# A change to a kernel

A Trainium2 kernel in Tile for eight cores. Each change is traced through the code before it is run; then its result is given, and at the end why.

## The inputs

From the reference program:

~~~python
kernel_name = 'mk_conv_preact_d2_conv_nchw768_9aa759'
~~~

The reference program's inputs, by name, type and shape, before any split over the cores:

~~~text
x: bfloat16 [2, 768, 64, 64]
L0_conv_in_proj_w: bfloat16 [1536, 768]
L0_conv_conv_w: bfloat16 [1536, 1, 3, 3]
L0_conv_conv_b: bfloat16 [1536]
L0_conv_x_proj_w: bfloat16 [56, 1536]
L0_conv_dt_w: bfloat16 [1, 1536, 48]
L0_conv_dt_b: bfloat16 [1, 1536]
L0_conv_A_log: bfloat16 [1, 1536, 4]
L0_conv_D_param: bfloat16 [1, 1536]
L0_conv_ln_g: bfloat16 [1536]
L0_conv_ln_b: bfloat16 [1536]
L0_conv_out_proj_w: bfloat16 [768, 1536]
L1_conv_w1: bfloat16 [2, 32, 24, 96]
L1_conv_b1: bfloat16 [2, 32, 96]
L1_conv_w2: bfloat16 [2, 32, 96, 24]
L1_conv_b2: bfloat16 [2, 32, 24]
~~~

## The kernel

This version passes the check below. Parts that the changes do not touch are left out, as marked.

~~~python
import contextlib
import math
import ml_dtypes
import numpy as np
import concourse.bass as bass
from concourse import mybir
from concourse.kernels.custom_comms import mesh
from concourse.libnrt import PhysicalAddress
from concourse.replica_groups import get_dma_mask_from_physical, logical_to_physical_core_id
F32 = mybir.dt.float32
BF = mybir.dt.bfloat16
ACT = mybir.ActivationFunctionType
OP = mybir.AluOpType
GROUPS = [list(range(8))]
PSUM = bass.MemoryType.PSUM
DRAM = bass.MemoryType.DRAM
NCH = 4
CT = 1024
LAM = 0.01
def input_shard_spec():
    q = ("core_b", "hbm")
    a = ("core_a", "core_b", "hbm")
    return {
        "L0_conv_in_proj_w": (q, None),
        "L0_conv_conv_w": (q, None, None, None),
        "L0_conv_conv_b": (q,),
        "L0_conv_x_proj_w": (None, q),
        "L0_conv_dt_w": (None, q, None),
# ... lines 29 to 34 stand in the diff
        "L1_conv_b2": (None, a, None),
    }
def _routes(arm):
    r = arm.logical % 8
    phys = [logical_to_physical_core_id(arm.logical - r + k, arm.node_id_4) for k in range(8)]
    masks = [get_dma_mask_from_physical(p, phys[0]) for p in phys]
    return r, PhysicalAddress.from_phys(phys[0], node_id=arm.node_id_4), masks
def _send_to_rank0(tc, cc, recv, dst, src, final):
    for arm in tc.SwitchCoreId([mybir.EngineType.Pool, mybir.EngineType.SP]):
        r, to, masks = _routes(arm)
        if r:
# ... lines 46 to 92 left out
def kernel(tc, ins, outs):
# ... lines 94 to 103 left out
    g3b_d = nc.inline_tensor(np.stack([g3[:, cm], g3[:, 48 + cm]], 1).copy(), name="gn2_sum_b")
    idf_d = nc.inline_tensor(np.eye(128, dtype=np.float32), name="ident_f")
    xv = ins["x"].rearrange("b (k p) h w -> p (b k) (h w)", p=128)
    es = contextlib.ExitStack()
    with es:
        per = es.enter_context(tc.tile_pool(name="per", bufs=1))
# ... lines 110 to 113 left out
        idb = T("id")
# ... lines 115 to 121 left out
        oc = per.tile([128, 128], BF, name="oc")
# ... lines 123 to 125 left out
        nc.vector.memset(oc[:], 1.0 / 128.0)
        def l1_weights():
            w1v, w2v, b1v = ins["L1_conv_w1"], ins["L1_conv_w2"], ins["L1_conv_b1"]
            nc.sync.dma_start(out=g3t[:], in_=g3b_d[:, :, :])
            nc.sync.dma_start(out=idf2[:], in_=idf_d[0:96, 0:96])
            b2v = ins["L1_conv_b2"].rearrange("(o a) g c -> o (a g c)", o=1)
            nc.sync.dma_start(out=b2t[:], in_=b2v.to_broadcast([128, 192]))
            for r in range(2):
                for hf in range(2):
                    for g2 in range(2):
                        g = hf * 2 + g2
                        for o in range(2):
                            nc.sync.dma_start(out=W1[r * 64 + g2 * 24:r * 64 + g2 * 24 + 24, hf, o * 192 + g2 * 96:o * 192 + g2 * 96 + 96], in_=w1v[r, g])
                        f0 = r * 192 + g2 * 96
                        for mt in range(3):
                            lo, hi = max(f0, mt * 128), min(f0 + 96, mt * 128 + 128)
                            if lo < hi:
                                nc.sync.dma_start(out=B1b[lo - mt * 128:hi - mt * 128, hf * 3 + mt:hf * 3 + mt + 1], in_=b1v[r, g, lo - f0:hi - f0].unsqueeze(1))
                                for o in range(2):
                                    nc.sync.dma_start(out=W2[lo - mt * 128:hi - mt * 128, hf, mt, o * 48 + g2 * 24:o * 48 + g2 * 24 + 24], in_=w2v[r, g, lo - f0:hi - f0, :])
        def l1_weights2():
            nc.vector.tensor_scalar(W1[64:128, :, 0:192], W1[64:128, :, 0:192], -1.0, None, OP.mult)
            nc.vector.tensor_scalar(W2[64:128, :, 1, 0:48], W2[64:128, :, 1, 0:48], -1.0, None, OP.mult)
            nc.vector.tensor_scalar(W2[:, :, 2, 0:48], W2[:, :, 2, 0:48], -1.0, None, OP.mult)
# ... lines 150 to 152 left out
        def rsqrt(a):
            nc.gpsimd.tensor_scalar(a, a, 1e-5, None, OP.add)
            nc.gpsimd.tensor_tensor(a, a, mh[0:a.shape[0], 0:a.shape[1]], OP.pow)
        def layer0():
            l0 = contextlib.ExitStack()
            with l0:
                wp = l0.enter_context(tc.tile_pool(name="wp", bufs=1))
                psm = l0.enter_context(tc.tile_pool(name="psm", bufs=3, space=PSUM))
                ps1 = l0.enter_context(tc.tile_pool(name="ps1", bufs=1, space=PSUM))
                drp = l0.enter_context(tc.tile_pool(name="drp", bufs=2, space=DRAM))
                a2 = l0.enter_context(tc.tile_pool(name="a2", bufs=2))
                a1 = l0.enter_context(tc.tile_pool(name="a1", bufs=1))
                def mmtile():
                    return psm.tile([128, 512], F32, name="mm")
# ... lines 167 to 174 stand in the diff
                mr = wp.tile([128, 6, 2], F32, name="mr")
                idf = wp.tile([128, 128], F32, name="idf")
                dg = wp.tile([128, 54, 64], BF, name="dg")
                dgD = wp.tile([128, 3, 128], BF, name="dgD")
                car = wp.tile([128, 3, 4], BF, name="car")
                pv = wp.tile([128, 3, 7], BF, name="pv")
                pf = wp.tile([128, 3, 7], F32, name="pf")
                An = wp.tile([128, 3, 4], F32, name="An")
                convw = wp.tile([128, 6, 9], BF, name="convw")
                on = wp.tile([128, 128], BF, name="on")
                nc.gpsimd.memset(car[:], 0.0)
                nc.gpsimd.memset(on[:], 1.0)
                E_ = mybir.EngineType
                ORD = {E_.PE, E_.Activation, E_.DVE, E_.Pool}
                xtiles = {}
                def load_x(c):
                    xb = []
                    for i in range(2):
                        xb.append(a2.tile([128, 6, 512], BF, name="xb"))
                        rb = 2 * c + i
                        nc.sync.dma_start(out=xb[i][:], in_=xv[:, bass.ds(bsel * 6, 6), rb * 512:(rb + 1) * 512])
                    xh = None
                    if c < NCH - 1:
                        xh = a2.tile([128, 6, 64], BF, name="xh")
                        nc.sync.dma_start(out=xh[:], in_=xv[:, bass.ds(bsel * 6, 6), (c + 1) * CT:(c + 1) * CT + 64])
                    return xb, xh
                def in_begin(c):
                    xs = a2.tile([128, 6, 10, 66], BF, name="xs")
                    xtiles[c] = xs
                    nc.gpsimd.memset(xs[:, :, :, 0:1], 0.0)
                    nc.gpsimd.memset(xs[:, :, :, 65:66], 0.0)
                    if c == 0:
                        nc.gpsimd.memset(xs[0:64, :, 0, :], 0.0)
                    if c == NCH - 1:
                        nc.gpsimd.memset(xs[64:128, :, 9, :], 0.0)
                def in_tile(c, t, xb):
                    xs = xtiles[c]
                    p = mmtile()
                    for kt in range(6):
                        for i in range(2):
                            nc.tensor.matmul(p[64 * i:64 * i + 64, :], Wi[:, kt, t * 64:(t + 1) * 64], xb[i][:, kt, :], start=(kt == 0), stop=(kt == 5), tile_position=(0, 64 * i))
                    nc.scalar.activation(xs[:, t, 1:9, 1:65], p[:].rearrange("p (a b) -> p a b", a=8), ACT.Identity, bias=nb[:, t:t + 1])
                def in_halo(c, xh):
                    xs = xtiles[c]
                    p = smtile()
# ... lines 220 to 226 stand in the diff
                    nc.sync.dma_start(out=xs[0:64, a:b, 9, 1:65], in_=xs[64:128, a:b, 1, 1:65])
                    if c > 0:
# ... lines 229 to 259 stand in the diff
                    for t in range(3):
                        for hf in range(2):
                            nc.tensor.matmul(p[64 * hf:64 * hf + 64, :], xpT[:, t, :], u[:, t, hf * 512:(hf + 1) * 512], start=(t == 0), stop=(t == 2), tile_position=(0, 64 * hf))
                    return p
                def gather(p):
                    xp = a1.tile([128, 512], BF, name="xp")
                    nc.vector.tensor_copy(xp[:], p[:])
                    ag = a1.tile([128, 8, 512], BF, name="ag")
                    mesh.tile_mesh_allgather_device(tc, ag[:], xp[:], "R p c -> S p R c", replica_groups=GROUPS)
                    return ag
# ... lines 270 to 277 stand in the diff
                    for bb, lo, hi in ((0, 0, 2048), (1, 1024, 4096), (0, 2048, 4096), (1, 0, 1024)):
                        nc.sync.dma_start(out=xst[:, bb, lo:hi], in_=xcv[bass.ds(pid * 96, 96), bb, lo:hi])
                    gst = st0.tile([96, 96], F32, name="gst")
                    nc.sync.dma_start(out=gst[:], in_=g3_d[:, :])
                    wi = st0.tile([128, 3, 768], BF, name="wi")
                    nc.sync.dma_start(out=wi[:], in_=ins["L0_conv_in_proj_w"].rearrange("(t p) k -> p t k", p=128))
                    nc.sync.dma_start(out=tab[:], in_=tab_d[:, :])
                    for i in range(2):
                        nc.sync.dma_start(out=convw[i * 64:i * 64 + 64], in_=ins["L0_conv_conv_w"].rearrange("(t p) o a b -> p t (o a b)", p=64))
                    x0 = load_x(0)
                    xpw = st0.tile([56, 384], BF, name="xpw")
                    nc.sync.dma_start(out=xpw[:], in_=ins["L0_conv_x_proj_w"][:, :])
                    dtw = st0.tile([128, 3, 48], BF, name="dtw")
                    nc.sync.dma_start(out=dtw[:], in_=ins["L0_conv_dt_w"].rearrange("o (t p) r -> p (o t) r", p=128))
                    nc.sync.dma_start(out=pv[:, :, 0], in_=ins["L0_conv_conv_b"].rearrange("(t p) -> p t", p=128))
                    nc.sync.dma_start(out=pv[:, :, 1], in_=ins["L0_conv_dt_b"].rearrange("o (t p) -> p (o t)", p=128))
                    nc.sync.dma_start(out=pv[:, :, 2], in_=ins["L0_conv_D_param"].rearrange("o (t p) -> p (o t)", p=128))
                    nc.sync.dma_start(out=pv[:, :, 3:7], in_=ins["L0_conv_A_log"].rearrange("o (t p) n -> p (o t) n", p=128))
                    nc.sync.dma_start(out=idf[:], in_=idf_d[:, :])
                    sc = st0.tile([96, 2, 2], F32, name="sc")
                    junk = st0.tile([96, 3072], BF, name="junk")
                    acc = st0.tile([96, 2], F32, name="acc")
                    nc.scalar.activation(junk[:], xst[:, 1, 1024:4096], ACT.Identity, accum_out=acc[:, 0:1])
                    nc.scalar.activation(junk[:], xst[:, 1, 1024:4096], ACT.Square, accum_out=acc[:, 1:2])
                    st = st0.tile([96, 10, 6], F32, name="bst")
# ... lines 303 to 306 left out
                    m2 = st0.tile([96, 2], F32, name="m2")
                    nc.vector.tensor_tensor(m2[:], sc[:, :, 0], sc[:, :, 0], OP.mult)
                    nc.vector.tensor_tensor(sc[:, :, 1], sc[:, :, 1], m2[:], OP.add)
                    nc.vector.tensor_scalar(acc[:], acc[:], 1.0 / 4096.0, None, OP.mult)
                    nc.vector.scalar_tensor_tensor(sc[:, 1, :], sc[:, 1, :], 0.25, acc[:], OP.mult, OP.add)
                    gp = smtile()
                    nc.tensor.matmul(gp[0:96, 0:4], gst[:], sc[:].rearrange("p a b -> p (a b)"), start=True, stop=True)
                    gs = st0.tile([96, 2, 2], F32, name="gs")
                    nc.vector.tensor_scalar(gs[:].rearrange("p a b -> p (a b)"), gp[0:96, 0:4], 4096.0, None, OP.mult)
                    gm = st0.tile([96, 2], F32, name="gm")
                    nc.vector.tensor_tensor(gm[:], gs[:, :, 0], gs[:, :, 0], OP.mult)
                    nc.vector.tensor_tensor(gs[:, :, 1], gs[:, :, 1], gm[:], OP.subtract)
                    rsqrt(gs[:, :, 1])
                    gall = drp.tile([8, 96, 4], F32, name="gall")
# ... lines 321 to 334 stand in the diff
                    wr = st0.tile([128, 6, 384], BF, name="wr")
                    for kt in range(6):
                        p = psm.tile([128, 384], BF, name="mm")
                        for t in range(3):
                            nc.tensor.transpose(p[:, t * 128:(t + 1) * 128], wi[:, t, kt * 128:(kt + 1) * 128], idb)
                        nc.vector.tensor_copy(wr[:, kt, :], p[:])
                    id64 = T("id64")
                    nc.vector.tensor_tensor(dg[:], id64.unsqueeze(1).to_broadcast([128, 54, 64]), convw[:].rearrange("p a b -> p (a b)").unsqueeze(2).to_broadcast([128, 54, 64]), OP.mult)
                    p = psm.tile([128, 3, 56], BF, name="mm")
                    for t in range(3):
                        nc.tensor.transpose(p[:, t, :], xpw[:, t * 128:(t + 1) * 128], idb[0:56, 0:56])
                    nc.gpsimd.memset(xpT[:], 0.0)
                    nc.vector.tensor_copy(xpT[:, :, 0:56], p[:])
                    p = psm.tile([48, 3, 128], BF, name="mm")
                    for t in range(3):
                        nc.tensor.transpose(p[:, t, :], dtw[:, t, :], idb)
                    nc.gpsimd.memset(dtT[:], 0.0)
                    for i in range(2):
                        nc.vector.tensor_copy(dtT[i * 64:i * 64 + 48], p[:])
                    for t in range(3):
# ... lines 355 to 376 stand in the diff
                        nc.vector.tensor_copy(mhl[:, :, 0], mr[:, :, 0])
                        nc.vector.tensor_tensor(mhl[:, :, 1], mr[:, :, 0], mhl[:, :, 0], OP.subtract)
                        nbp = ps1.tile([128, 512], F32, name="yp0")
                        for t in range(6):
                            for kt in range(6):
                                for i in range(2):
                                    nc.tensor.matmul(nbp[64 * i:64 * i + 64, 2 * t:2 * t + 2], Wi[:, kt, t * 64:(t + 1) * 64], mhl[:, kt, :], start=(kt == 0), stop=(kt == 5), tile_position=(0, 64 * i))
# ... lines 384 to 390 stand in the diff
                        for t in range(4, 6):
# ... lines 392 to 411 stand in the diff
                d5 = l0.enter_context(tc.tile_pool(name="d5", bufs=4, reuse_waits="tile"))
                def summ(ag):
                    p = smtile()
                    for j in range(4):
                        nc.tensor.matmul(p[:], idb, ag[:, bass.ds(bsel * 4 + j, 1), :], start=(j == 0), stop=(j == 3))
                    xd = d1.tile([128, 512], BF, name="xd")
                    nc.vector.tensor_copy(xd[:], p[:])
                    bcd = drp.tile([8, CT], BF, name="bcd")
                    for hf in range(2):
                        nc.sync.dma_start(out=bcd[:, hf * 512:(hf + 1) * 512], in_=xd[64 * hf + 48:64 * hf + 56, :])
                    bc = d2.tile([128, 8, CT], BF, name="bc")
# ... lines 423 to 435 stand in the diff
                def step(K):
                    c, t, n = K // 12, (K % 12) // 4, K % 4
                    if n == 0:
                        dus[0] = d1.tile([128, CT], BF, name="du")
                        nc.vector.tensor_tensor(dus[0][:], DE[c][:, t, :], U[c][:, t, :], OP.mult)
                    db = d1.tile([128, CT], BF, name="db")
                    nc.vector.tensor_tensor(db[:], dus[0][:], BC[c][:, n, :], OP.mult)
                    h = d2.tile([128, CT], BF, name="h")
                    nc.vector.tensor_tensor_scan(h[:], dAs.pop(K)[:], db[:], 0.0 if c == 0 else car[:, t, n:n + 1], OP.mult, OP.add)
                    if c < LAST:
                        nc.gpsimd.tensor_copy(car[:, t, n:n + 1], h[:, CT - 1:CT])
                    hc = d5.tile([128, CT], BF, name="hc")
                    hcs[K] = hc
                    (nc.vector if K >= 12 * NCH - 2 else nc.gpsimd).tensor_tensor(hc[:], h[:], BC[c][:, 4 + n, :], OP.mult)
                def expo(K):
                    c, t, n = K // 12, (K % 12) // 4, K % 4
                    dAs[K] = d3.tile([128, CT], F32, name="dA")
                    nc.scalar.activation(dAs[K][:], DE[c][:, t, :], ACT.Exp, scale=An[:, t, n:n + 1])
                def ysum(K):
                    c, t, n = K // 12, (K % 12) // 4, K % 4
                    if t == 0 and n == 0:
                        YS[c] = d1.tile([128, 8, 3, 128] if c < LAST else [128, 3, 8, 128], BF, name="ys")
                    if n == 0:
                        yps[0] = [ps1.tile([128, 512], F32, name="yp%d" % hf) for hf in range(2)]
                        for hf in range(2):
                            nc.tensor.matmul(yps[0][hf][:], dgD[:, t, :], U[c][:, t, hf * 512:(hf + 1) * 512], start=True, stop=False)
                    hc = hcs.pop(K)
                    for hf in range(2):
                        nc.tensor.matmul(yps[0][hf][:], idb, hc[:, hf * 512:(hf + 1) * 512], start=False, stop=(n == 3))
                    if n == 3:
                        for hf in range(2):
                            dst = YS[c][:, hf * 4:hf * 4 + 4, t, :] if c < LAST else YS[c][:, t, hf * 4:hf * 4 + 4, :]
                            nc.scalar.copy(dst, yps[0][hf][:].rearrange("p (a b) -> p a b", a=4))
                def exch(c):
                    YR[c] = dl.tile([128, 8, 384], BF, name="yr")
                    mesh.tile_mesh_alltoall_device(tc, YR[c][:], YS[c][:].rearrange("p s t f -> p s (t f)"), replica_groups=GROUPS)
                def exch_t(c, t):
                    if t == 0:
                        yl = a1.tile([128, 8, 512], BF, name="ag")
                        YR[c] = yl[:].rearrange("p a b -> p (a b)")[:, 0:3072].rearrange("p (t s f) -> p t s f", t=3, s=8)
                    mesh.tile_mesh_alltoall_device(tc, YR[c][:, t], YS[c][:, t], replica_groups=GROUPS)
                XR = {}
                def xrload(c):
                    XR[c] = dl.tile([128, 2, 6, 128], BF, name="xr")
                    for bb in range(2):
                        nc.sync.dma_start(out=XR[c][:, bb], in_=xv[:, bb * 6:bb * 6 + 6, bass.ds(pid * 128 + c * CT, 128)])
                def resid(c):
                    XT[c] = dl.tile([128, 2, 768], BF, name="xtb")
# ... lines 484 to 490 stand in the diff
                OA = {}
                def opm(c, bb, kts):
                    if (c, bb) not in OA:
                        if c == LAST and bb == 1:
                            OA[c, bb] = [mmtile()[:], mmtile()[:]]
                        else:
                            o2 = ps1.tile([128, 2, 512], F32, name="oA")
                            OA[c, bb] = [o2[:, 0, :], o2[:, 1, :]]
                    A0, A1 = OA[c, bb]
                    for kt in kts:
# ... lines 501 to 531 stand in the diff
                        nc.gpsimd.tensor_tensor(x1[:], XA[0][:], XT[c][:, bb, :], OP.add)
                    else:
# ... lines 534 to 540 stand in the diff
                    for K in range(3):
                        expo(K)
                    for t in range(4, 6):
# ... lines 544 to 551 stand in the diff
                    return g
                def mids(c):
# ... lines 554 to 594 stand in the diff
                at(B + 12, lambda: xrload(LAST))
                at(B + 13, lambda: resid(LAST))
                with tc.manual_schedule(engines=ORD):
                    N = 12 * NCH
                    nxt = 3
                    for K in range(N + 3):
                        if 2 <= K < N + 2:
# ... lines 602 to 608 stand in the diff
                            nxt += 1
                    for bb in range(2):
                        opm(LAST, bb, [0, 3, 6, 9, 1, 4, 7, 10, 2, 5, 8, 11])
                        ostat(LAST, bb)
                        oscale(LAST, bb)
                        osend(LAST, bb)
        layer0()
        with tc.tile_pool(name="l1a", bufs=1) as la, tc.tile_pool(name="l1b", bufs=2) as lb, \
                tc.tile_pool(name="l1h", bufs=2) as lh, tc.tile_pool(name="l1d", bufs=1, space=DRAM) as ld, contextlib.ExitStack() as lx, \
                tc.tile_pool(name="l1p", bufs=2, space=PSUM) as lp, tc.tile_pool(name="l1q", bufs=4, space=PSUM) as lq:
            def pt():
# ... lines 620 to 625 left out
            cc = lx.enter_context(tc.collective(replica_groups=GROUPS, shared_outs=[a[:] for a in als], sems=8))
            turn = [0]
            def evac(o, i):
                turn[0] ^= 1
                if turn[0]:
                    nc.scalar.copy(o, i)
# ... lines 632 to 635 left out
            def l1(bb):
                Y = lb.tile([96, 64, 64], BF, name="Y")
                gr = pq()
                for g in range(4):
                    p = pt()
                    for i in range(8):
                        l = X[:, bb, g * 8 + i, :]
# ... lines 643 to 647 left out
                nc.vector.tensor_reduce(st[:, 0:1], Y[:, 0, :], mybir.AxisListType.X, OP.add)
                nc.vector.tensor_scalar(st[:, 0:1], st[:, 0:1], 8.0, None, OP.mult)
                gj2 = lb.tile([96, 96], F32, name="gj2")
                nc.vector.scalar_tensor_tensor(gj2[:], gr[0:96, 0:96], 1.0, idf2[:], OP.mult, OP.mult, accum_out=st[:, 1:2])
                p = pq()
                for hf in range(2):
                    nc.tensor.matmul(p[:, hf * 2:hf * 2 + 2], g3t[:, hf, :], st[:], start=True, stop=True)
                ms = lb.tile([128, 2, 4], F32, name="ms")
                nc.vector.tensor_copy(ms[:, :, 0:2], p[:, 0:4].rearrange("p (a b) -> p a b", a=2))
                nc.vector.tensor_tensor(ms[:, :, 2], ms[:, :, 0], ms[:, :, 0], OP.mult)
                nc.vector.tensor_tensor(ms[:, :, 1], ms[:, :, 1], ms[:, :, 2], OP.subtract)
                for hf in range(2):
                    rsqrt(ms[:, hf, 1:2])
                nc.vector.scalar_tensor_tensor(ms[:, :, 3], ms[:, :, 0], -64.0, ms[:, :, 1], OP.mult, OP.mult)
                Z = lb.tile([128, 33 * 96], BF, name="Z")
                nc.gpsimd.memset(Z[:, 32 * 96:], 0.0)
                for g in range(2):
                    p = ptb()
                    for i in range(16):
                        j = g * 16 + i
                        nc.tensor.transpose(p[:, i // 8, (i % 8) * 96:(i % 8) * 96 + 96], Y[:, 2 * j:2 * j + 2, :].rearrange("c r h -> c (r h)"), idb[0:96, 0:96])
                    evac(Z[:, g * 1536:(g + 1) * 1536].rearrange("p (a b) -> p a b", a=2), p[:, :, 0:768])
                    yield
                S = lb.tile([128, 2, 33, 64], BF, name="S")
                for g in range(5):
                    us = [u for u in range(g * 8, min(g * 8 + 8, 33))]
                    n = len(us) * 64
                    for hf in range(2):
                        p = pq()
                        for u in us:
                            for r in range(2):
# ... lines 679 to 682 left out
                                j = max(u - 1, 0) * 96 + hf * 48
# ... lines 684 to 696 left out
                def mlp1(k):
                    u0, u1 = chunks[k][0]
# ... lines 699 to 710 left out
                def mlp2(k):
                    u0 = chunks[k][0][0]
                    t0, t1 = chunks[k][1]
                    H = Hs.pop(k)
                    U = lh.tile([128, 4, 192], BF, name="U")
# ... lines 716 to 719 left out
                    for i, tt in enumerate(range(t0, t1)):
# ... lines 721 to 726 left out
                        for j in range(6):
                            hf, mt = j // 3, j % 3
# ... lines 729 to 743 left out
                def s3(k):
                    t0, t1 = chunks[k][1]
                    U = Us.pop(k)
# ... lines 747 to 779 left out
                for e in range(4):
# ... lines 781 to 790 left out
                    _send_to_rank0(tc, cc, cc.sems[bb * 4 + e], al[:], O[:], ov[1:8])
# ... lines 792 to 803 left out
~~~

## The check

Each version is built for the chip and then run in the instruction-level simulator with its race detector on. The run must end, and the outputs must be finite and agree with the reference within bounds. A version can fail by a data race, a semaphore race, a deadlock, NaN or inf, wrong values, a read of memory that it has not written, or a refusal by the build. The simulator fills memory that was never written with NaN and refuses most reads of bytes that still belong to an earlier tile. Tile gives a tile its slot at its first write; tiles of one tag take their slots in the order in which the code first writes them, while other ready work may be reordered; a deadlock over slots is found when the kernel is built.

## Change 1, to the kernel above

~~~diff
--- before.py
+++ after.py
@@ -29,6 +29,7 @@
         "L0_conv_dt_b": (None, q),
         "L0_conv_A_log": (None, q, None),
         "L0_conv_D_param": (None, q),
+        "L0_conv_out_proj_w": (a, None),
         "L1_conv_w1": (None, a, None, None),
         "L1_conv_b1": (None, a, None),
         "L1_conv_w2": (None, a, None, None),
@@ -167,8 +168,8 @@
                 def smtile():
                     return ps1.tile([128, 512], F32, name="sm")
                 Wi = wp.tile([128, 6, 384], BF, name="Wi")
-                Wo = wp.tile([128, 12, 772], BF, name="Wo")
-                wdg = wp.tile([128, 6, 128], BF, name="wdg")
+                Wo = wp.tile([128, 8, 13, 98], BF, name="Wo")
+                wmy = wp.tile([128, 13, 98], BF, name="wmy")
                 xpT = wp.tile([128, 3, 64], BF, name="xpT")
                 dtT = wp.tile([128, 3, 128], BF, name="dtT")
                 nb = wp.tile([128, 6], F32, name="nb")
@@ -220,7 +221,7 @@
                     for t in range(6):
                         for kt in range(6):
                             nc.tensor.matmul(p[64:128, t * 64:t * 64 + 64], Wi[:, kt, t * 64:(t + 1) * 64], xh[:, kt, :], start=(kt == 0), stop=(kt == 5), tile_position=(0, 64))
-                    nc.vector.tensor_tensor(xs[64:128, :, 9, 1:65], p[64:128, 0:384].rearrange("p (a b) -> p a b", a=6), nb[64:128, :].unsqueeze(2).to_broadcast([64, 6, 64]), OP.add)
+                    return lambda: nc.vector.tensor_tensor(xs[64:128, :, 9, 1:65], p[64:128, 0:384].rearrange("p (a b) -> p a b", a=6), nb[64:128, :].unsqueeze(2).to_broadcast([64, 6, 64]), OP.add)
                 def rows(c, a, b):
                     xs = xtiles[c]
                     nc.sync.dma_start(out=xs[64:128, a:b, 0, 1:65], in_=xs[0:64, a:b, 8, 1:65])
@@ -229,31 +230,31 @@
                         nc.sync.dma_start(out=xs[0:64, a:b, 0, 1:65], in_=xtiles[c - 1][64:128, a:b, 8, 1:65])
                 def in_end(c, xh):
                     if xh is not None:
-                        in_halo(c, xh)
+                        in_halo(c, xh)()
                     rows(c, 0, 6)
+                def conv_t(c, t, ps):
+                    xs = xtiles[c]
+                    for k in range(9):
+                        dy, dx = k // 3, k % 3
+                        for i in range(2):
+                            for c2 in range(2):
+                                nc.tensor.matmul(ps[i][64 * c2:64 * c2 + 64, :].rearrange("p (a b) -> p a b", a=8), dg[64 * i:64 * i + 64, (t * 2 + c2) * 9 + k, :], xs[64 * i:64 * i + 64, t * 2 + c2, dy:dy + 8, dx:dx + 64], start=(k == 0), stop=(k == 8), tile_position=(64 * i, 64 * c2))
                 def conv(c):
-                    xs = xtiles[c]
                     res = []
-                    for t in range(3):
-                        if t == 2:
-                            o2 = ps1.tile([128, 2, 512], F32, name="oA")
-                            ps = [o2[:, 0, :], o2[:, 1, :]]
-                        elif t == 1:
-                            ps = [mmtile()[:], smtile()[:]]
-                        else:
-                            ps = [mmtile()[:], mmtile()[:]]
+                    for t in range(2):
+                        ps = [mmtile(), mmtile() if t == 0 else smtile()]
                         res.append(ps)
-                        for k in range(9):
-                            dy, dx = k // 3, k % 3
-                            for i in range(2):
-                                for c2 in range(2):
-                                    nc.tensor.matmul(ps[i][64 * c2:64 * c2 + 64, :].rearrange("p (a b) -> p a b", a=8), dg[64 * i:64 * i + 64, (t * 2 + c2) * 9 + k, :], xs[64 * i:64 * i + 64, t * 2 + c2, dy:dy + 8, dx:dx + 64], start=(k == 0), stop=(k == 8), tile_position=(64 * i, 64 * c2))
+                        conv_t(c, t, ps)
                     return res
-                def silu(res):
+                def silu(c, res):
                     u = a2.tile([128, 3, CT], BF, name="u")
-                    for t in range(3):
+                    for t in (0, 1, 2):
                         for i in range(2):
-                            nc.scalar.activation(u[:, t, i * 512:(i + 1) * 512], res[t][i], ACT.Silu, bias=pf[:, t, 0:1])
+                            nc.scalar.activation(u[:, t, i * 512:(i + 1) * 512], res[t][i][:], ACT.Silu, bias=pf[:, t, 0:1])
+                        if t == 0:
+                            ps = [mmtile(), mmtile()]
+                            res.append(ps)
+                            conv_t(c, 2, ps)
                     return u
                 def xproj(u):
                     p = smtile()
@@ -270,8 +271,6 @@
                 U, DE, BC, AG, XD, YS, YR, XT, CV, XP, XL = ({} for _ in range(11))
                 tmp = contextlib.ExitStack()
                 with tmp:
-                    stb = tmp.enter_context(tc.tile_pool(name="stb", bufs=1))
-                    wo = stb.tile([128, 6, 1536], BF, name="wo")
                     st0 = tmp.enter_context(tc.tile_pool(name="st0", bufs=1))
                     xst = st0.tile([96, 2, 4096], BF, name="xst")
                     xcv = ins["x"].rearrange("b c h w -> c b (h w)")
@@ -321,14 +320,13 @@
                     mesh.tile_mesh_allgather_device(tc, gall[:], gs[:].rearrange("p a b -> p (a b)"), "R p c -> S R p c", replica_groups=GROUPS)
                     gv = gall[:].rearrange("r p c -> (r p) c").rearrange("(t p) (b s) -> p t b s", p=128, b=2)
                     nc.sync.dma_start(out=mr[:].rearrange("p t (o s) -> p t o s", o=1), in_=gv[:, :, bass.ds(bsel, 1), :])
-                    gB = st0.tile([128, 1536], BF, name="gB")
-                    bB = st0.tile([128, 1536], BF, name="bB")
-                    for h in range(2):
-                        nc.gpsimd.tensor_copy(wo[:, 3 * h:3 * h + 1, 0:1], mr[:, 0:1, 0:1])
-                        nc.sync.dma_start(out=wo[:, 3 * h:3 * h + 3], in_=ins["L0_conv_out_proj_w"].rearrange("(t p) d -> p t d", p=128)[:, 3 * h:3 * h + 3])
-                        if h == 0:
-                            nc.sync.dma_start(out=bB[:], in_=ins["L0_conv_ln_b"].rearrange("(o k) -> o k", o=1).partition_broadcast(128))
-                            nc.sync.dma_start(out=gB[:], in_=ins["L0_conv_ln_g"].rearrange("(o k) -> o k", o=1).partition_broadcast(128))
+                    won = st0.tile([96, 1536], BF, name="won")
+                    gB = st0.tile([96, 1536], BF, name="gB")
+                    bB = st0.tile([96, 1536], BF, name="bB")
+                    nc.gpsimd.tensor_copy(won[:, 0:1], mr[0:96, 0, 0:1])
+                    nc.sync.dma_start(out=won[:], in_=ins["L0_conv_out_proj_w"][:, :])
+                    nc.sync.dma_start(out=bB[:], in_=ins["L0_conv_ln_b"].rearrange("(o k) -> o k", o=1).partition_broadcast(96))
+                    nc.sync.dma_start(out=gB[:], in_=ins["L0_conv_ln_g"].rearrange("(o k) -> o k", o=1).partition_broadcast(96))
                     nc.vector.tensor_copy(pf[:], pv[:])
                     nc.scalar.activation(An[:], pf[:, :, 3:7], ACT.Exp)
                     nc.vector.tensor_scalar(An[:], An[:], -1.0, None, OP.mult)
@@ -355,22 +353,27 @@
                         nc.vector.tensor_scalar(dgD[:, t, :], idb, pf[:, t, 2:3], None, OP.mult)
                     mhl = st0.tile([128, 6, 2], BF, name="mhl")
                     nbs = st0.tile([128, 6, 2], F32, name="nbs")
-                    wsum = wp.tile([128, 6, 2], F32, name="wsum")
+                    wsum = st0.tile([96, 2], F32, name="wsum")
+                    wdg = st0.tile([96, 96], BF, name="wdg")
+                    junkw = st0.tile([96, 1536], BF, name="junkw")
                     in_begin(0)
                     in_begin(1)
-                    def wred(t):
-                        nc.vector.scalar_tensor_tensor(junkw[:], wo[:, t, :], 1.0, bB[:], OP.mult, OP.mult, accum_out=wsum[:, t, 0:1])
-                        nc.vector.scalar_tensor_tensor(wo[:, t, :], wo[:, t, :], 1.0, gB[:], OP.mult, OP.mult, accum_out=wsum[:, t, 1:2])
-                        nc.vector.tensor_scalar(wsum[:, t, 1:2], wsum[:, t, 1:2], 1.0 / 1536.0, None, OP.mult)
-                        nc.vector.tensor_scalar(wo[:, t, :], wo[:, t, :], wsum[:, t, 1:2], None, OP.subtract)
-                        nc.vector.tensor_scalar(wdg[:, t, :], idb, wsum[:, t, 0:1], None, OP.mult)
-                    junkw = st0.tile([128, 1536], BF, name="junkw")
-                    def wprep(kts):
-                        for kt in kts:
-                            p = psm.tile([128, 768], BF, name="mm")
-                            for t in range(6):
-                                nc.tensor.transpose(p[:, t * 128:(t + 1) * 128], wo[:, t, kt * 128:(kt + 1) * 128], idb)
-                            nc.scalar.copy(Wo[:, kt, 0:768], p[:])
+                    nc.gpsimd.memset(wmy[:, :, 96:98], 1.0)
+                    def wred():
+                        nc.vector.scalar_tensor_tensor(junkw[:], won[:], 1.0, bB[:], OP.mult, OP.mult, accum_out=wsum[:, 0:1])
+                        nc.vector.scalar_tensor_tensor(won[:], won[:], 1.0, gB[:], OP.mult, OP.mult, accum_out=wsum[:, 1:2])
+                        nc.vector.tensor_scalar(wsum[:, 1:2], wsum[:, 1:2], 1.0 / 1536.0, None, OP.mult)
+                        nc.vector.tensor_scalar(won[:], won[:], wsum[:, 1:2], None, OP.subtract)
+                        nc.vector.tensor_scalar(wdg[:], idb[0:96, 0:96], wsum[:, 0:1], None, OP.mult)
+                    def wprep():
+                        for h in range(2):
+                            p = psm.tile([128, 6, 96], BF, name="mm")
+                            for k in range(6):
+                                nc.tensor.transpose(p[:, k, :], won[:, (h * 6 + k) * 128:(h * 6 + k + 1) * 128], idb[0:96, 0:96])
+                            nc.scalar.copy(wmy[:, h * 6:h * 6 + 6, 0:96], p[:])
+                        p = mmtile()
+                        nc.tensor.matmul(p[:, 0:96], on[0:96, :], wdg[:], start=True, stop=True)
+                        nc.scalar.copy(wmy[:, 12, 0:96], p[:, 0:96])
                     with tc.manual_schedule(engines=ORD):
                         for kt in range(6):
                             nc.vector.tensor_scalar(Wi[:, kt, :], wr[:, kt, :], mr[:, kt, 1:2], None, OP.mult)
@@ -384,7 +387,7 @@
                         nc.vector.tensor_copy(nbs[:].rearrange("p a b -> p (a b)"), nbp[:, 0:12])
                         nc.vector.scalar_tensor_tensor(nb[:], nbs[:, :, 0], -1.0, nbs[:, :, 1], OP.mult, OP.subtract)
                         in_tile(0, 0, x0[0])
-                        in_halo(0, x0[1])
+                        in_halo(0, x0[1])()
                         for t in range(1, 4):
                             in_tile(0, t, x0[0])
                         rows(0, 0, 4)
@@ -392,20 +395,18 @@
                             in_tile(0, t, x0[0])
                         rows(0, 4, 6)
                         XL[1] = load_x(1)
-                        for t in range(4):
-                            wred(t)
                         cv0 = conv(0)
-                        u0 = silu(cv0)
+                        u0 = silu(0, cv0)
                         in_tile(1, 0, XL[1][0])
                         px = xproj(u0)
                         ag0 = gather(px)
-                        for t in range(4, 6):
-                            wred(t)
-                        for t in range(1, 4):
+                        wred()
+                        for t in range(1, 3):
                             in_tile(1, t, XL[1][0])
+                        wprep()
+                        in_tile(1, 3, XL[1][0])
                 dl = l0.enter_context(tc.tile_pool(name="dl", bufs=1, reuse_waits="tile"))
                 dl2 = l0.enter_context(tc.tile_pool(name="dl2", bufs=2, reuse_waits="tile"))
-                pad = dl.tile([128, 800], BF, name="pad")
                 d2 = l0.enter_context(tc.tile_pool(name="d2", bufs=2, reuse_waits="tile"))
                 d1 = l0.enter_context(tc.tile_pool(name="d1", bufs=1, reuse_waits="tile"))
                 d3 = l0.enter_context(tc.tile_pool(name="d3", bufs=4, reuse_waits="tile"))
@@ -423,13 +424,15 @@
                     for lo, hi in ((0, 1), (1, 4), (4, 8)):
                         nc.sync.dma_start(out=bc[:, lo:hi, :], in_=bcd[lo:hi, :].partition_broadcast(128))
                     return xd, bc
-                def delta(xd):
+                def delta_h(xd, de, js):
+                    for j in js:
+                        t, hf = j // 2, j % 2
+                        p = mmtile()
+                        nc.tensor.matmul(p[:], dtT[64 * hf:64 * hf + 64, t, :], xd[64 * hf:64 * hf + 64, :], start=True, stop=True, tile_position=(64 * hf, 0))
+                        nc.scalar.activation(de[:, t, hf * 512:(hf + 1) * 512], p[:], ACT.Softplus, bias=pf[:, t, 1:2])
+                def delta(xd, js=range(6)):
                     de = d2.tile([128, 3, CT], BF, name="de")
-                    for t in range(3):
-                        for hf in range(2):
-                            p = mmtile()
-                            nc.tensor.matmul(p[:], dtT[64 * hf:64 * hf + 64, t, :], xd[64 * hf:64 * hf + 64, :], start=True, stop=True, tile_position=(64 * hf, 0))
-                            nc.scalar.activation(de[:, t, hf * 512:(hf + 1) * 512], p[:], ACT.Softplus, bias=pf[:, t, 1:2])
+                    delta_h(xd, de, js)
                     return de
                 dAs, hcs, yps, dus = {}, {}, {}, {}
                 LAST = NCH - 1
@@ -484,7 +487,7 @@
                     for bb in range(2):
                         for s in range(2):
                             p = mmtile()
-                            nc.tensor.matmul(p[:, 0:384], on[:], wdg[:, s * 3:s * 3 + 3, :], start=True, stop=False, skip_group_check=True)
+                            nc.tensor.matmul(p[:, 0:384], oc[:], Wo[:, s * 4:s * 4 + 4, 12, 0:96], start=True, stop=False, skip_group_check=True)
                             for k in range(3):
                                 nc.tensor.matmul(p[:, k * 128:(k + 1) * 128], XR[c][:, bb, s * 3 + k, :], idb, start=False, stop=(k == 2), skip_group_check=True)
                             nc.scalar.copy(XT[c][:, bb, s * 384:(s + 1) * 384], p[:, 0:384])
@@ -501,31 +504,35 @@
                         j, t = kt // 3, kt % 3
                         l = YR[c][:, bb * 4 + j, t * 128:t * 128 + 128] if c < LAST else YR[c][:, t, bb * 4 + j, :]
                         s0, sp = kt == kts[0] and kt == 0, kt == 11
-                        nc.tensor.matmul(A0[:, 0:384], l, Wo[:, kt, 0:384], start=s0, stop=sp, skip_group_check=True)
+                        nc.tensor.matmul(A0[:, 0:384], l, Wo[:, 0:4, kt, 0:96], start=s0, stop=sp, skip_group_check=True)
                         nc.tensor.matmul(A0[:, 384:512], l, l, start=False, stop=sp, skip_group_check=True)
-                        nc.tensor.matmul(A1[:, 0:385], l, Wo[:, kt, 384:769], start=s0, stop=sp, skip_group_check=True)
+                        nc.tensor.matmul(A1[:, 0:388], l, Wo[:, 4:8, kt, 0:97], start=s0, stop=sp, skip_group_check=True)
                 SS = {}
                 def ostat(c, bb):
                     A0, A1 = OA[c, bb]
                     gj = dl.tile([128, 128], BF, name="gj")
                     ss = SS[c, bb] = dl2.tile([128, 4], F32, name="ss")
                     nc.vector.scalar_tensor_tensor(gj[:], A0[:, 384:512], 1.0 / 1536.0, idf[:], OP.mult, OP.mult, accum_out=ss[:, 0:1])
-                    nc.vector.tensor_scalar(ss[:, 1:2], A1[:, 384:385], 1.0 / 1536.0, None, OP.mult)
+                    nc.vector.tensor_scalar(ss[:, 1:2], A1[:, 96:97], 1.0 / 1536.0, None, OP.mult)
                     nc.vector.tensor_tensor(ss[:, 2:3], ss[:, 1:2], ss[:, 1:2], OP.mult)
                     nc.vector.tensor_tensor(ss[:, 3:4], ss[:, 0:1], ss[:, 2:3], OP.subtract)
                     rsqrt(ss[:, 3:4])
                 XA = {}
+                def av(s, A0, A1):
+                    if s == 0:
+                        return A0[:, 0:384].rearrange("p (a b) -> p a b", a=4)
+                    return A1[:, 0:388].rearrange("p (a b) -> p a b", a=4)[:, :, 0:96]
                 def oscale(c, bb):
                     A0, A1 = OA[c, bb]
                     ss = SS[c, bb]
                     if c < LAST:
                         XA[0] = dl.tile([128, 768], BF, name="xa")
                         for s in range(2):
-                            nc.scalar.activation(XA[0][:, s * 384:s * 384 + 384], (A0, A1)[s][:, 0:384], ACT.Identity, scale=ss[:, 3:4])
+                            nc.scalar.activation(XA[0][:, s * 384:s * 384 + 384].rearrange("p (a b) -> p a b", a=4), av(s, A0, A1), ACT.Identity, scale=ss[:, 3:4])
                     else:
                         XA[0] = dl2.tile([128, 768], BF, name="x1")
                         for s in range(2):
-                            nc.vector.scalar_tensor_tensor(XA[0][:, s * 384:s * 384 + 384], (A0, A1)[s][:, 0:384], ss[:, 3:4], XT[c][:, bb, s * 384:s * 384 + 384], OP.mult, OP.add)
+                            nc.vector.scalar_tensor_tensor(XA[0][:, s * 384:s * 384 + 384].rearrange("p (a b) -> p a b", a=4), av(s, A0, A1), ss[:, 3:4], XT[c][:, bb, s * 384:s * 384 + 384].rearrange("p (a b) -> p a b", a=4), OP.mult, OP.add)
                 def osend(c, bb):
                     if c < LAST:
                         x1 = dl2.tile([128, 768], BF, name="x1")
@@ -534,7 +541,6 @@
                         x1 = XA[0]
                     mesh.tile_mesh_alltoall_device(tc, X[:, bb, c * 8:(c + 1) * 8, :], x1[:].rearrange("p (s f) -> p s f", s=8), replica_groups=GROUPS)
                 U[0] = u0
-                nc.gpsimd.memset(Wo[:, :, 768:769], 1.0)
                 with tc.manual_schedule(engines=ORD):
                     XD[0], BC[0] = summ(ag0)
                     DE[0] = delta(XD[0])
@@ -544,8 +550,8 @@
                         in_tile(1, t, XL[1][0])
                     in_end(1, XL[1][1])
                 plan = {}
-                def at(K, fn):
-                    plan.setdefault(K, []).append(fn)
+                def at(K, fn, late=0):
+                    plan.setdefault(K, []).append((late, fn))
                 def sett(d, k, f):
                     def g():
                         d[k] = f()
@@ -554,41 +560,49 @@
                     XD[c], BC[c] = summ(AG[c])
                 at(2, l1_weights)
                 at(30, l1_weights2)
-                at(1, sett(XL, 2, lambda: load_x(2)))
+                at(2, sett(XL, 2, lambda: load_x(2)))
                 at(5, lambda: in_begin(2))
                 at(11, sett(XL, 3, lambda: load_x(3)))
                 at(14, lambda: in_begin(3))
-                for j in range(4):
-                    at(5 + j, lambda j=j: wprep((3 * j, 3 * j + 1, 3 * j + 2)))
-                OFF = (1, 1, 3)
+                at(3, lambda: mesh.tile_mesh_allgather_device(tc, Wo[:].rearrange("p r a b -> p r (a b)"), wmy[:].rearrange("p a b -> p (a b)"), "R p c -> S p R c", replica_groups=GROUPS))
+                HL, DQ = {}, {}
+                def dfin(c):
+                    delta_h(XD[c], DQ[c], range(3, 6))
+                    DE[c] = DQ[c]
+                XL_HALO = {2: 9, 3: None}
+                OFF = (1, 0, 0)
                 for c in range(LAST):
                     B = 12 * c + OFF[c]
                     at(B, sett(CV, c + 1, lambda c=c: conv(c + 1)))
-                    at(B + 3, sett(U, c + 1, lambda c=c: silu(CV[c + 1])))
+                    at(B + 3, sett(U, c + 1, lambda c=c: silu(c + 1, CV[c + 1])))
                     at(B + 4, sett(XP, c + 1, lambda c=c: xproj(U[c + 1])))
-                    at(B + 5, sett(AG, c + 1, lambda c=c: gather(XP[c + 1])))
-                    at(B + 7, lambda c=c: mids(c + 1))
-                    at(B + 8, sett(DE, c + 1, lambda c=c: delta(XD[c + 1])))
-                for c, steps in ((2, (5, 6, 7, 8, 10, 11)), (3, (18, 20, 22, 23, 24, 25))):
+                    at(B + (5 if c == 0 else 6), sett(AG, c + 1, lambda c=c: gather(XP[c + 1])))
+                    at(B + (7 if c == 0 else 8), lambda c=c: mids(c + 1))
+                    at(B + 9, sett(DQ, c + 1, lambda c=c: delta(XD[c + 1], range(3))))
+                    at(B + 9, lambda c=c: dfin(c + 1), 1)
+                for c, steps in ((2, (6, 6, 7, 8, 9, 9)), (3, (16, 17, 18, 19, 20, 22))):
                     for t, K in enumerate(steps):
-                        at(K, lambda c=c, t=t: in_tile(c, t, XL[c][0]))
-                    at(steps[5], lambda c=c: in_end(c, XL[c][1]))
+                        at(K, lambda c=c, t=t: in_tile(c, t, XL[c][0]), 2)
+                    if XL_HALO[c] is not None:
+                        at(XL_HALO[c], sett(HL, c, lambda c=c: in_halo(c, XL[c][1])), 3)
+                        at(XL_HALO[c] + 2, lambda c=c: HL[c](), 3)
+                    at(steps[3], lambda c=c: rows(c, 0, 4), 3)
+                    at(steps[5], lambda c=c: rows(c, 4, 6), 3)
                 for c in range(LAST):
-                    at(12 * c + 14, lambda c=c: exch(c))
+                    at(12 * c + 15, lambda c=c: exch(c))
                     B = 12 * c + 12
                     at(B + 2, lambda c=c: xrload(c))
                     at(B + 5, lambda c=c: opm(c, 0, range(0, 6)))
                     at(B + 6, lambda c=c: opm(c, 0, range(6, 12)))
-                    at(B + 8, lambda c=c: ostat(c, 0))
+                    at(B + 7, lambda c=c: ostat(c, 0))
                     at(B + 8, lambda c=c: resid(c))
-                    at(B + 9, lambda c=c: oscale(c, 0))
-                    at(B + 10, lambda c=c: osend(c, 0))
-                    z = 0 if c + 1 < LAST else 1
-                    at(B + 10 - z, lambda c=c: opm(c, 1, range(0, 6)))
-                    at(B + 11 - z, lambda c=c: opm(c, 1, range(6, 12)))
-                    at(B + 12 - z, lambda c=c: ostat(c, 1))
-                    at(B + 13 - z, lambda c=c: oscale(c, 1))
-                    at(B + 14 - z, lambda c=c: osend(c, 1))
+                    at(B + 8, lambda c=c: oscale(c, 0))
+                    at(B + 9, lambda c=c: osend(c, 0))
+                    at(B + 9, lambda c=c: opm(c, 1, range(0, 6)))
+                    at(B + 10, lambda c=c: opm(c, 1, range(6, 12)))
+                    at(B + 12, lambda c=c: ostat(c, 1))
+                    at(B + 13, lambda c=c: oscale(c, 1))
+                    at(B + 14, lambda c=c: osend(c, 1))
                 B = 12 * LAST
                 for t in range(3):
                     at(B + 4 * t + 6, lambda t=t: exch_t(LAST, t))
@@ -602,7 +616,7 @@
                             ysum(K - 2)
                         if K < N:
                             step(K)
-                        for fn in plan.get(K, ()):
+                        for _, fn in sorted(plan.get(K, ()), key=lambda e: e[0]):
                             fn()
                         while nxt < N and nxt <= K + 3 and nxt // 12 in DE:
                             expo(nxt)
~~~

### Trace

1. The hunks, in order.
- Spec: `L0_conv_out_proj_w` is sharded by `a`, 768/8 = 96 rows per core.
- `Wo` becomes [128, 8, 13, 98]; new `wmy` [128, 13, 98]; the old `wdg` leaves `wp`.
- `in_halo` returns its DVE add as a lambda (tag `sm`).
- `conv` does t = 0, 1; `silu` takes `c` and runs t = 2 on two `mm` tiles. `oA` is left to `opm`.
- `stb`/`wo` go; `won`, `gB`, `bB` have 96 partitions.
- `wred`/`wprep` build `wmy` in the prologue; `pad` goes.
- `delta` is split into halves.
- `resid` and `opm` index the new `Wo`, and `ostat`, `av`, `oscale` the new column layout of `A1`; the `Wo` memset goes.
- The plan gets a `late` key, new steps and an allgather `wmy` -> `Wo` at K = 3.

2. Shard order. Does block R of `Wo` hold output channels 96R to 96R+95? `a` is (core_a, core_b, hbm), and `q` drops core_a; `summ` picks `bsel * 4 + j`, so rank = core_a*4 + q shard. The L1 weights already use `a`. The gather's "R p c -> S p R c" puts rank R at `Wo[:, R]`, matching `Wo[:, 0:4]` for channels 0..383 and `Wo[:, 4:8]` for 384..767.

3. Values in `wmy`. `wprep` transposes `won[:, kt*128:...]`, [96,128] -> [128,96], into `p[:, k, :]`: 6*96*2 = 1152 bytes, one bank, each run even and 4-byte aligned, which the Trainium skill (PSUM) needs for 2-byte transposes. Then `wmy[:, 0:12, 0:96]` is filled over h = 0, 1. `on[0:96,:]` with diagonal `wdg` gives wsum[n] on all 128 rows, stored at index 12. Columns 96:98 are memset to 1.0. All 13*98 elements are written before the gather.

4. Consumers. `resid` multiplies `oc` (1/128 everywhere) by row 12: 128 * wsum/128 = wsum, as the old diagonal under `on` gave. In `opm`, A1 takes 4*97 = 388 columns of 512; column 96 of the first block is l times ones, so `A1[:, 96:97]` is the channel sum that `A1[:, 384:385]` was. `av` skips columns 96 of the other blocks. A0 uses 384 + 128 = 512. `start` is set only at kt 0, and the `l, l` product at 384:512 begins on cleared bits, so it overwrites. The shapes of 3-D moving operand against flat output have the form of the old `wdg[:, s*3:s*3+3, :]`. DVE in `oscale` has one PSUM tensor and one SBUF tensor, which is legal.

5. `won` ordering. The Pool copy writes `won[:, 0:1]`, then the load overwrites it: a tracked WAW. `wred` reads `won`, `bB`, `gB` after their loads. `wred` and `wprep` run inside `tmp`, so nothing there is used after the pool closes. `wmy` is in `wp` and lives on to K = 3.

6. `mm` (3 slots) around `conv`. `conv` holds two for t0, one for t1, plus `sm`, until `silu` three steps later. Does any `mm` user fall in between? OFF gives windows K 1..4, 12..15, 24..27. `in_tile(2)` is at 6,6,7,8,9,9; `in_tile(3)` at 16..22; `delta` at 10, 21, 33; `resid` at 20, 32, 44, 49. None falls inside. Within `silu`, ACT reads t0, which frees two slots; PE then writes t2; ACT reads t1 and t2. No cycle.

7. `sm` (1 slot). conv 1..4, xproj 5 to gather 6, summ 8, halo matmuls 9 to the DVE add at 11, conv 12..15, xproj 16 to gather 18, summ 20, conv 24..27, xproj 28 to gather 30, summ 32. Intervals are disjoint. At K = 9 nothing else takes `sm`.

8. Conv inputs. For c = 2, t 0..3 are done at K = 8 with late 2, `rows(2,0,4)` follows with late 3; t 4, 5 and `rows(2,4,6)` at 9; row 9 of the upper half at 11; `conv(2)` at 12. For c = 3 the halo is None and row 9 is memset; rows at 19 and 22, conv at 24. `in_begin(3)` at 14 reuses the slot of xtiles[1], last read by `conv_t(1, 2)` at 4 and `rows(2, ...)` at 8 and 9. `load_x(3)` at 11 follows the last `in_tile(2)` at 9. All close.

9. `u`, `de`, `dA`. `u` for c = 2 is written at 15; U[0] is last read by `ysum(8)` at 10. DE[1] is set at K = 10 by `dfin` (late 1, after DQ), and `expo(12)`, `expo(13)` follow at 10, before `step(12)`. DE[2] at 21, DE[3] at 33 with `expo(24)`, `expo(36)` the same step. `pop(K)` always finds its entry.

10. Exchange. YS[0] is complete at K = 13; `exch(0)` is at 15; the next YS is first written at K = 17. YR[0] is read through 22 (`opm(0,1)`), and `exch(1)` is at 27. `oA`: (0,0) from 17 to `oscale` at 20, (0,1) from 21 to 25, the next from 29. These close.

11. The lost `z`. `osend(2, 1)` moves from 49 to 50, while `resid(LAST)` stays at 49 (`at(B + 13, ...)`, B = 36). `xtb` has one buffer in `dl`; does `resid(LAST)` write XT[3] while XT[2] is still to be read? The ACT copy must wait for the Pool add of K = 50. ACT order at 49 is the `ysum(47)` copies, `oscale(2,1)`, then the `resid` copies, since the c loop enters its entries first. The Pool add needs only XA from `oscale(2,1)`, and Pool has no `step` at 48 or later; its rsqrt of K = 48 needs DVE only. PE's fourth `resid` group waits on `mm`, but `opm(2,1)` was at 45 and 46. At 50 `osend` is entered before `exch_t(LAST, 2)`. So Pool reaches the add without ACT passing `resid`: a wait across engines, with no cycle. It holds as long as the manual order is per engine, as `engines=ORD` says.

12. The gather at K = 3. `Wo` has no earlier owner or writer, being in `wp`. First readers are `opm(0,0)` at 17 and `resid(0)` at 20, both of the tile that the collective writes. Its 1274 elements per row fit the form of the existing gathers. The internals of the helper are not printed.

13. Space. In `wp`: 20384 + 2548 - 18528 - 1536 - 48 = +2820 bytes; `pad` frees 1600. The prologue loses `wo` (18432) and gains 3072 plus a little. The total cannot be formed from the printed lines; growth is small. PSUM: 3 mm + sm + yp0 + yp1 + 2 for oA = 8 banks, unchanged.

14. Weighing. Numbers, slots and written-before-read all close. The riskiest new access is the XT[3] write at K = 49 against the XT[2] read at 50, which closes because the Pool add depends only on the earlier `oscale` on ACT. The lesser doubts are SBUF space and the unseen collective helper. The forecast is that the version passes.

Verdict before the run: it passes the check (chance of passing: 75 in 100).

### Result

The version passed the check.

## Why change 1 passed

A near version read memory that it had not written, or went out of bounds:

~~~text
concourse.bass_interp.WorkerFailure: Worker process crashed during simulation: 2 (exit code 1), 4 (exit code 1), 5 (exit code 1), 7 (exit code 1)
Worker 2 raised RuntimeError: Attempt to read data for sbuf tensor wmy_138 (id: 19) accessed memory that's partially uninitialized
(The other workers' errors are in this exception's `raised`, and on stderr.)
~~~

From that version to this one:

~~~diff
--- before.py
+++ after.py
@@ -359,5 +359,5 @@
                     in_begin(0)
                     in_begin(1)
-                    nc.gpsimd.memset(wmy[:, 0:12, 96:97], 1.0)
+                    nc.gpsimd.memset(wmy[:, :, 96:98], 1.0)
                     def wred():
                         nc.vector.scalar_tensor_tensor(junkw[:], won[:], 1.0, bB[:], OP.mult, OP.mult, accum_out=wsum[:, 0:1])
~~~

The place that could most easily break is the send of the whole `wmy` tile. At K = 3 the plan calls `tile_mesh_allgather_device(tc, Wo[:]..., wmy[:].rearrange("p a b -> p (a b)"), ...)`, which reads all 13*98 = 1274 elements on each of 128 partitions. So every element must have a writer, including those no matmul uses.

Three writes cover it. `nc.scalar.copy(wmy[:, h * 6:h * 6 + 6, 0:96], p[:])` fills rows 0 to 11, `nc.scalar.copy(wmy[:, 12, 0:96], p[:, 0:96])` fills row 12, and `nc.gpsimd.memset(wmy[:, :, 96:98], 1.0)` fills columns 96 and 97 of all 13 rows: 1152 + 96 + 26 = 1274.

The near version wrote `wmy[:, 0:12, 96:97]`, only 12 elements. Column 97 of every row and column 96 of row 12 stayed unwritten, 14 elements per partition. Its message, "sbuf tensor wmy_138 ... partially uninitialized", names that tile; the reading instruction is not named, but the gather is the only printed read of `wmy`. The memset is the only line that differs.

The rule comes from the message and the check: the read of a source tile by an allgather like this one is refused if it includes unwritten bytes, even where the values are padding that `Wo[:, 4:8, kt, 0:97]` never reaches.

On a chip. No chip run of this version is shown, and a pass in the simulator leaves that open.

The trace in hindsight. The forecast was right. Step 3 decided it: "All 13*98 elements are written before the gather", from the transposed copies, the row 12 copy and the memset of columns 96:98. That is the line the near version lacked.

Recounted: 6*96*2 = 1152 bytes, 4*97 = 388 columns, 20384 + 2548 - 18528 - 1536 - 48 = 2820 bytes. 

Step 14 ranked the `XT` wait at K = 49 and 50 as the riskiest access rather than this one. The pass settles that wait, the space that step 13 could not total, and the helper whose internals step 12 left unseen. Step 11 also leaned on manual order being per engine, taken from `engines=ORD`.

To carry over. When a change sends a padded tile whole through a collective, count the elements each printed write covers against the full tile, padding columns and the odd last row included, since unused padding is still read by the send.
